# A change to a kernel

A Trainium2 kernel in raw Bass. Each change is traced through the code before it is run; then its result is given, and at the end why.

## The inputs

The reference program's inputs, by name, type and shape:

~~~text
L0_attn_x: float32 [2, 512, 256]
L0_attn_Wq: float32 [3, 256, 256]
L0_attn_Wk: float32 [3, 256, 256]
L0_attn_Wv: float32 [3, 256, 256]
L0_attn_fc_w: float32 [256, 256]
L0_attn_fc_b: float32 [256]
L0_ffn_W_up: float32 [1024, 256]
L0_ffn_W_gate: float32 [1024, 256]
L0_ffn_W_down: float32 [256, 1024]
L1_attn_W_Q: float32 [16, 256, 128]
L1_attn_W_K: float32 [16, 256, 128]
L1_attn_W_V: float32 [16, 256, 128]
L1_attn_W_O: float32 [16, 128, 256]
L1_attn_b_Q: float32 [16, 128]
L1_attn_b_K: float32 [16, 128]
L1_attn_b_V: float32 [16, 128]
L1_attn_b_O: float32 [256]
L1_ffn_weight: float32 [256, 256]
L1_ffn_bias: float32 [256]
~~~

## The kernel

This version passes the check below. Parts that the changes do not touch are left out, as marked.

~~~python
from contextlib import ExitStack
import concourse.bass as bass
from concourse import mybir
F32 = mybir.dt.float32
F32R = mybir.dt.float32r
BF16 = mybir.dt.bfloat16
ALU = mybir.AluOpType
ACT = mybir.ActivationFunctionType
AX = mybir.AxisListType
RADD = bass.bass_isa.ReduceOp.add
P = 128
D = 256
KD = D // P
HALVES = 2
SEQ = 512
CT = SEQ // P
TILES = HALVES * CT
EPS = 1e-5
H0 = 3
WARM = 8
DE = 1024
ECH = DE // P
FFN_STEPS = HALVES * ECH
QUAD = P // 4
H1 = 16
DH = 128
PAIRS = H1 // 2
WINDOWS = 2 * H1
QSCALE = float(1.0 / (DH ** 0.5))
MASKED = 1e30
HIGHEST = 3.0e38
W_COLS = KD * 2 * DH
PACK = 4 * W_COLS + 6
QMAX = 127.0
QMIN = -128.0
ROUND = 1.5 * 2.0 ** 23
def build(nc, x, wq0, wk0, wv0, fcT, fcb, wupT, wgateT, wdownT, pack1, bo1, qw, qb, out):
    ctx = ExitStack()
    with ctx:
        def sb(name, shape, dt=F32, where=ctx):
            return where.enter_context(nc.sbuf_tensor(name, shape, dt))
        def sem(name):
            return ctx.enter_context(nc.semaphore(name))
        X = sb("X", [P, TILES, D])
        XN = sb("XN", [P, CT, D])
        XT_hi = sb("XT_hi", [P, KD, HALVES * SEQ], F32R)
        XT_lo = sb("XT_lo", [P, KD, HALVES * SEQ], F32R)
        ident = sb("ident", [P, P])
        ident_b = sb("ident_b", [P, P], BF16)
        ones = sb("ones", [P, P])
        causal = sb("causal", [P, SEQ])
        neg_half = sb("neg_half", [P, CT])
        table = sb("table", [P, 1])
# ... lines 54 to 107 left out
        BT = [sb(f"BT{i}", [P, CT, 2, P], F32, memb) for i in range(2)]
        MV = [sb(f"MV{i}", [P, CT, 2, P], F32, memb) for i in range(2)]
# ... lines 110 to 113 left out
        XQT = sb("XQT", [P, TILES, KD, P], BF16)
        OUT = sb("OUT", [P, TILES, D])
# ... lines 116 to 121 left out
        SM = sb("SM", [P, 2, SEQ])
        PR = sb("PR", [P, CT, SEQ])
# ... lines 124 to 126 left out
        SIL = sb("SIL", [P, 3, SEQ], F32, memf)
        HID = sb("HID", [P, 3, SEQ], F32, memf)
# ... lines 129 to 143 left out
        bank = [ctx.enter_context(nc.psum_tensor(f"bank{i}", [P, 512], F32)) for i in range(8)]
        ld_x = [sem(f"ld_x{b}") for b in range(HALVES)]
        ld_qk0 = [sem(f"ld_qk0_{h}") for h in range(H0)]
        ld_v0 = [sem(f"ld_v0_{h}") for h in range(H0)]
        ld_fc, ld_bias, ld_qw = sem("ld_fc"), sem("ld_bias"), sem("ld_qw")
        warm_set = sem("warm_set")
        ld_w = [sem(f"ld_w{i}") for i in range(3)]
        ld_pack = sem("ld_pack")
        st_out = sem("st_out")
        table_set = sem("table_set")
        pool_step, consts, masks = sem("pool_step"), sem("consts"), sem("masks")
        ln_stats, ln_aggr, ln_var = sem("ln_stats"), sem("ln_aggr"), sem("ln_var")
        ln_rstd, ln_norm = sem("ln_rstd"), sem("ln_norm")
        xt_psum, xt_hi, xt_lo = sem("xt_psum"), sem("xt_hi"), sem("xt_lo")
        x_biased, x_added = sem("x_biased"), sem("x_added")
        qw_step, qw_diag = sem("qw_step"), sem("qw_diag")
        qw_psum, qw_done = sem("qw_psum"), sem("qw_done")
        pj0_psum, pj0_hi, pj0_done = sem("pj0_psum"), sem("pj0_hi"), sem("pj0_done")
        s0_psum, s0_max, s0_exp = sem("s0_psum"), sem("s0_max"), sem("s0_exp")
        e0_hi, e0_lo, r0 = sem("e0_hi"), sem("e0_lo"), sem("r0")
        o0_psum = sem("o0_psum")
        t_abs, t_sum, t_step, t_neg, t_ready = (sem(n) for n in ("t_abs", "t_sum", "t_step", "t_neg", "t_ready"))
        up_psum, gate_psum, silu_done, prod_done = (sem(n) for n in ("up_psum", "gate_psum", "silu_done", "prod_done"))
        hid_hi, hid_lo, down_done = sem("hid_hi"), sem("hid_lo"), sem("down_done")
        wa_hi, wa_dve, wa_pool = sem("wa_hi"), sem("wa_dve"), sem("wa_pool")
        wb_dve, wb_pool, bv_ready = sem("wb_dve"), sem("wb_pool"), sem("bv_ready")
        pj_psum, pj_hi, pj_lo = sem("pj_psum"), sem("pj_hi"), sem("pj_lo")
        s_psum, s_max, s_exp, s_rec, p_norm = (sem(n) for n in ("s_psum", "s_max", "s_exp", "s_rec", "p_norm"))
        t_psum, pt_hi, t_free = sem("t_psum"), sem("pt_hi"), sem("t_free")
        bt_zero, bt_done = sem("bt_zero"), sem("bt_done")
        moved = [sem(f"moved{i}") for i in range(2)]
        mv_hi, mv_lo = sem("mv_hi"), sem("mv_lo")
        z_psum, z_hi, z_free = sem("z_psum"), sem("z_hi"), sem("z_free")
        o_psum, o_free = sem("o_psum"), sem("o_free")
        q_absmax, q_scale, q_inv, q_clip, q_round = (
            sem(n) for n in ("q_absmax", "q_scale", "q_inv", "q_clip", "q_round"))
        q_ready, qt_psum, qt_done, y_psum = (sem(n) for n in ("q_ready", "qt_psum", "qt_done", "y_psum"))
        y_scaled, y_weighted = sem("y_scaled"), sem("y_weighted")
        y_product = sem("y_product")
        y_done = sem("y_done")
        block = ctx.enter_context(nc.Block())
        def steps(text):
            return [(step[0], int(step[1])) for step in text.split()]
        FIRST_MOVED, LAST_MOVED = 1, WINDOWS - 7
        STEADY_PE = steps("T0 T1 S0 O0 S1 Q0 S2 K1 S3 B0 V2")
        STEADY_ACT = steps("T0 T1 W2 S0 C2 C3 S1 Q0 S2 K1 S3 B0")
        STEADY_DVE = steps("T0 T1 S0 W2 O0 S1 Q0 S2 R0 K1 S3 R1 U2 B0 U3")
        EVEN_PE = steps("T0 T1 S0 O0 T2 T3 S1 Q0 S2 O1 K1 A0 S3 V2")
        EVEN_ACT = steps("T0 T1 W2 S0 T2 T3 S1 Q0 S2 K1 A0 S3")
        EVEN_DVE = steps("T0 T1 S0 W2 O0 T2 T3 S1 Q0 S2 O1 R0 K1 S3 A0 R1")
        ODD_PE = steps("T0 T1 S0 Q0 T2 T3 S1 S2 K1 A0 S3 V2")
        ODD_ACT = steps("T0 T1 W2 S0 Q0 T2 T3 S1 S2 K1 A0 S3")
        PE_ORDER = {w: STEADY_PE for w in range(2, LAST_MOVED + 1)} | {
            0: steps("T0 T1 S0 T2 T3 S1 Q0 S2 K1 A0 S3 V2"),
            1: steps("T0 T1 S0 S1 Q0 S2 K1 S3 V2"),
            WINDOWS - 6: steps("T0 T1 S0 O0 S1 T2 Q0 S2 T3 K1 S3 B0 V2 A0"),
            WINDOWS - 5: EVEN_PE,
            WINDOWS - 4: EVEN_PE,
            WINDOWS - 3: ODD_PE,
            WINDOWS - 2: steps("T0 T1 S0 S1 O0 S2 T2 T3 S3 O1"),
            WINDOWS - 1: steps("T0 T1 B0 T2 A0 T3 O0 A1 O1 I0 I1")}
        ACT_ORDER = {w: STEADY_ACT for w in range(2, LAST_MOVED + 1)} | {
# ... lines 206 to 213 left out
        DVE_ORDER = {w: STEADY_DVE for w in range(2, LAST_MOVED)} | {
# ... lines 215 to 223 left out
        ORDERS = {"pe": PE_ORDER, "act": ACT_ORDER, "dve": DVE_ORDER}
        HALF_OF = [b for _ in range(PAIRS - 2) for b in range(HALVES)] + [0, 0, 1, 1]
        PAIR_OF = [p for p in range(PAIRS - 2) for _ in range(HALVES)] + [PAIRS - 2, PAIRS - 1] * 2
        FIRST_GROUP = [PAIR_OF.index(p) for p in range(PAIRS)]
        def place(w):
            return PAIR_OF[w // 2], HALF_OF[w // 2], w % 2
        def loads_v(w):
            return w % 2 == 0 and w // 2 + 1 in FIRST_GROUP[1:]
        def loads_o(w):
            return PAIRS - 1 if w == WINDOWS - 6 else PAIR_OF[w // 2 + 1] if loads_v(w) and w < WINDOWS - 8 else 0
        def loads_k(w):
            return w % 2 == 1 and (w + 3) // 2 in FIRST_GROUP[1:]
        def by_dma(w):
            return FIRST_MOVED <= w <= LAST_MOVED
        def moved_windows(w):
            return max(0, min(w, LAST_MOVED + 1) - FIRST_MOVED)
        def turns(w):
            return CT * w - 2 * moved_windows(w)
        def out_part(w, c):
            if w > LAST_MOVED + 2:
                return w // 2 - (w < WINDOWS - 1), c
            if w == LAST_MOVED + 2:
                return w // 2 - 1, c
            return (w - 3) // 2 if w % 2 else (w - 4) // 2, 1 - w % 2
        def window_work(engine, w):
            for kind, c in ORDERS[engine][w]:
                if w <= 2 and kind == "O":
                    continue
                yield kind, c
        def stage_refill(w):
            return 1 if w == 0 else PAIR_OF[w // 2 + 1] + 1 if loads_v(w) and w < WINDOWS - 8 else 0
        LN_BANKS = {0: (0, 1), 1: (0, 1), 2: (0, 1), 3: (0, 1), 4: (0, 1), 5: (6, 7)}
        GF_USES = 2 * H0
        def y_use(s, j):
            return GF_USES + (j if s == 0 else 2 + 6 * (s - 1) + CT + j)
        def v_use(s, m):
            return GF_USES + 2 + 6 * s + m
        def pj0_bank(use):
            return bank[3 + use % 3]
        QUANTISED = ((0, CT), (CT, CT + 2), (CT + 2, TILES))
        Y_BANKS = (1, 0, 1, 0, 2, 1, 3, 0)
        def q_bank(t, n=1):
            k = (0, 1, 6, 4)[t // 2]
            return bank[k][:].bitcast(BF16)[:, t % 2 * D:(t % 2 + n) * D]
        GROUPS = ((0, CT), (CT, CT + 2), (CT + 2, TILES))
        def out_bank(g, r):
            last_groups = {WINDOWS // 2 - 2: 0, WINDOWS // 2 - 1: 5}
            return bank[last_groups.get(g, 7) if r == 1 else 7]
        def split_mm(pe, dst, a_hi, a_lo, b_hi, b_lo, first, last, share=False):
            pe.matmul(dst, a_hi, b_hi, start=first, stop=False, skip_group_check=share)
            pe.matmul(dst, a_hi, b_lo, start=False, stop=False, skip_group_check=share)
            return pe.matmul(dst, a_lo, b_hi, start=False, stop=last, skip_group_check=share)
        def half_cols(b, c=0, n=CT):
            return slice(b * SEQ + c * P, b * SEQ + (c + n) * P)
        @block.sync
        def _(sp):
            for h in range(H0):
                sp.dma_start(Wk_sb[:, KD * h:KD * (h + 1), :],
                             wk0[h].rearrange("(k p) e -> p k e", p=P)).then_inc(ld_qk0[h], 16)
            sp.dma_start(X[:, 0:CT, :], x[0].rearrange("(c p) d -> p c d", p=P)).then_inc(ld_x[0], 16)
            for h in range(H0):
                sp.dma_start(Wv_sb[:, KD * h:KD * (h + 1), :],
                             wv0[h].rearrange("(k p) e -> p k e", p=P)).then_inc(ld_v0[h], 16)
            sp.dma_start(X[:, CT:TILES, :], x[1].rearrange("(c p) d -> p c d", p=P)).then_inc(ld_x[1], 16)
            for dst, row in ((fcb_bc, fcb), (bo_bc, bo1), (qb_bc, qb)):
                sp.dma_start(dst[:], row.rearrange("(a d) -> a d", a=1).to_broadcast([P, D])).then_inc(ld_bias, 16)
            sp.dma_start(qw_sb[:], qw.rearrange("(k p) d -> p k d", p=P)).then_inc(ld_qw, 16)
            for i, w in enumerate((wupT, wgateT)):
                sp.dma_start(wraw[:, i, :].rearrange("p (k e) -> p k e", k=KD),
                             w.rearrange("(k p) e -> p k e", p=P)).then_inc(ld_w[i], 16)
            sp.dma_start(wraw[:, 2, :].rearrange("p (k d) -> p k d", k=ECH),
                         wdownT.rearrange("(k p) d -> p k d", p=P)).then_inc(ld_w[2], 16)
            sp.dma_start(stage[:], pack1[0]).then_inc(ld_pack, 16)
            sp.wait_ge(bt_zero, 1)
            for w in range(FIRST_MOVED, LAST_MOVED + 1):
                sp.wait_ge(bt_done, 2 * moved_windows(w + 1))
                if w >= FIRST_MOVED + 2:
                    sp.wait_ge(mv_lo, 2 * moved_windows(w - 1))
                for j in range(CT):
                    for i in range(CT):
                        sp.dma_start(MV[w % 2][j * QUAD:(j + 1) * QUAD, :, :, i * QUAD:(i + 1) * QUAD],
                                     BT[w % 2][i * QUAD:(i + 1) * QUAD, :, :, j * QUAD:(j + 1) * QUAD]
                                     ).then_inc(moved[w % 2], 16)
            stores = ((y_done, CT, *GROUPS[0]), (y_done, CT + 2, *GROUPS[1]), (y_done, TILES, *GROUPS[2]))
            for ready, count, t0, t1 in stores:
                sp.wait_ge(ready, count)
                rows = slice(t0 % CT * P, (t0 % CT + t1 - t0) * P)
                sp.dma_start(out[t0 // CT, rows, :].rearrange("(c p) d -> p c d", p=P),
                             OUT[:, t0:t1, :]).then_inc(st_out, 16)
            sp.wait_ge(st_out, 16 * len(stores))
        @block.tensor
        def _(pe):
            def layernorm_turn(k):
                b = k % 2
                b0, b1 = LN_BANKS[k]
                for c in range(CT):
                    pe.wait_ge(ln_norm, CT * k + c + 1)
                    for j, bk in enumerate((b0, b1)):
                        mm = pe.transpose(bank[bk][:, c * P:(c + 1) * P], XN[:, c, j * P:(j + 1) * P], ident[:])
                mm.then_inc(xt_psum, 1)
            pe.wait_ge(warm_set, 1)
            for _ in range(WARM):
                pe.matmul(bank[0][:, 0:P], ones[:], ones[:], start=True, stop=True)
            for g in range(GF_USES):
                h = g % H0
                if g < H0:
                    pe.wait_ge(ld_qk0[h], 32)
                else:
                    pe.wait_ge(ld_v0[h], 16)
# ... lines 333 to 347 left out
            def int8_weights():
                pe.wait_ge(qw_diag, 1)
                for j in range(KD):
                    mm = pe.matmul(bank[6][:, j * P:(j + 1) * P], ones[:], diag[:, j, :], start=True, stop=True)
                mm.then_inc(qw_psum, 1)
                pe.wait_ge(qw_diag, 2)
                turned = bank[7][:].bitcast(BF16)
                for o in range(KD):
                    for d in range(KD):
                        mm = pe.transpose(turned[:, d * D + o * P:d * D + (o + 1) * P],
                                          wq_b[:, o, d * P:(d + 1) * P], ident_b[:])
                mm.then_inc(qw_psum, 1)
            def project_y(s):
                b, h = divmod(s, H0)
                pe.wait_ge(xt_lo, 2 * (b + 1))
                for j in range(KD):
                    use = y_use(s, j)
                    pe.wait_ge(pj0_done, use - 2)
                    for k in range(KD):
                        mm = split_mm(pe, pj0_bank(use)[:], GF_hi[:, h, k, j * P:(j + 1) * P],
                                      GF_lo[:, h, k, j * P:(j + 1) * P], XT_hi[:, k, half_cols(b)],
                                      XT_lo[:, k, half_cols(b)], k == 0, k == KD - 1)
                    mm.then_inc(pj0_psum, 1)
            def scores0(s, m):
                b, h = divmod(s, H0)
                i = CT * s + m
                if i >= 3:
                    pe.wait_ge(s0_exp, i - 2)
                if i == 2 * CT:
                    pe.wait_ge(xt_lo, 4)
                for k in range(KD):
                    mm = split_mm(pe, bank[i % 3][:], XT_hi[:, k, half_cols(b, m, 1)], XT_lo[:, k, half_cols(b, m, 1)],
                                  Y_hi[:, k, :], Y_lo[:, k, :], k == 0, k == KD - 1)
                mm.then_inc(s0_psum, 1)
            def values0(s, m):
                b, h = divmod(s, H0)
                use = v_use(s, m)
                pe.wait_ge(pj0_done, use - 2)
                for k in range(KD):
                    mm = split_mm(pe, pj0_bank(use)[:, 0:D], XT_hi[:, k, half_cols(b, m, 1)],
                                  XT_lo[:, k, half_cols(b, m, 1)], GF_hi[:, H0 + h, k, :], GF_lo[:, H0 + h, k, :],
                                  k == 0, k == KD - 1)
                mm.then_inc(pj0_psum, 1)
# ... lines 391 to 443 left out
            def down(q):
                b, e = divmod(q, ECH)
                pe.wait_ge(hid_lo, q + 1)
                if e == 0:
                    pe.wait_ge(x_added, CT * (HALVES + b))
                for c in range(CT):
                    dst = bank[6 + c // 2][:, (c % 2) * D:(c % 2 + 1) * D]
                    pe.matmul(dst, HID_hi[:, q % 3, c * P:(c + 1) * P], T_down[:, e, :],
                              start=(e == 0 and c % 2 == 0), stop=False, skip_group_check=True)
                    mm = pe.matmul(dst, HID_lo[:, q % 3, c * P:(c + 1) * P], T_down[:, e, :],
                                   start=False, stop=(e == ECH - 1), skip_group_check=True)
                mm.then_inc(down_done, 1)
# ... lines 456 to 464 left out
            def project_qk(w, which):
                p, b, h = place(w)
                if 3 * w + which >= 2:
                    pe.wait_ge(pj_lo, 3 * w + which - 1)
                for k in range(KD):
                    cols = slice(h * DH, (h + 1) * DH)
                    mm = split_mm(pe, bank[(3 * w + which) % 2][:], W_hi[p % 2][:, which, k, cols],
                                  W_lo[p % 2][:, which, k, cols], XT_hi[:, k, half_cols(b)],
                                  XT_lo[:, k, half_cols(b)], k == 0, k == KD - 1)
                mm.then_inc(pj_psum, 1)
            def project_v(w):
                p, b, part = place(w)
                pe.wait_ge(pj_lo, 3 * w + 1)
                for i in range(2):
                    c = 2 * part + i
                    for k in range(KD):
                        mm = split_mm(pe, bank[(3 * w + 2) % 2][:, i * 2 * DH:(i + 1) * 2 * DH],
                                      XT_hi[:, k, half_cols(b, c, 1)], XT_lo[:, k, half_cols(b, c, 1)],
                                      W_hi[p % 2][:, 2, k, :], W_lo[p % 2][:, 2, k, :], k == 0, k == KD - 1)
                mm.then_inc(pj_psum, 1)
            def scores(w, c):
# ... lines 486 to 491 left out
                dst = bank[2 + c % 2]
                cols = slice(c * P, (c + 1) * P)
                pe.matmul(dst[:, 0:n], Q_hi[:, slot, cols], K_hi[:, slot, 0:n], start=True, stop=False)
                pe.matmul(dst[:, 0:n], Q_hi[:, slot, cols], K_lo[:, slot, 0:n], start=False, stop=False)
                pe.matmul(dst[:, 0:n], Q_lo[:, slot, cols], K_hi[:, slot, 0:n], start=False,
                          stop=True).then_inc(s_psum, 1)
            def turn(w, c):
                pe.wait_ge(p_norm, 4 * w + c + 1)
                if w > 0 or c > 1:
                    pe.wait_ge(t_free, turns(w) + c - 1)
                for j in range(c + 1):
                    mm = pe.transpose(bank[4 + c % 2][:, j * P:(j + 1) * P], PR[:, c, j * P:(j + 1) * P], ident[:])
                mm.then_inc(t_psum, 1)
            def attend(w):
                g, h = divmod(w, 2)
                pe.wait_ge(t_free, turns(w + 1))
                if by_dma(w):
                    pe.wait_ge(mv_lo, 2 * moved_windows(w + 1))
                pe.wait_ge(z_free, w + 1)
                if h == 0:
                    pe.wait_ge(pj_lo, 6 * (g + 1))
                for j in range(CT):
                    q0 = j * P
                    v = (slice(None), CT * (g % 2) + j, slice(h * DH, (h + 1) * DH))
                    mm = split_mm(pe, bank[6][:, q0:SEQ], V_hi[v], V_lo[v], PT_hi[w % 2][:, j, q0:SEQ],
                                  PT_lo[w % 2][:, j, q0:SEQ],
                                  j == 0, j == CT - 1, share=True)
                mm.then_inc(z_psum, 1)
            def attend_half(r):
                w = WINDOWS - 1
                g, h = divmod(w, 2)
                pe.wait_ge(t_free, turns(w) + 2 + 2 * r)
                for j in range(2 * r + 2):
                    cols = slice(max(2 * r, j) * P, 2 * (r + 1) * P)
                    v = (slice(None), CT * (g % 2) + j, slice(h * DH, (h + 1) * DH))
                    mm = split_mm(pe, bank[2 + r][:, cols], V_hi[v], V_lo[v], PT_hi[w % 2][:, j, cols],
                                  PT_lo[w % 2][:, j, cols],
                                  j == 0, j == 2 * r + 1, share=True)
                mm.then_inc(z_psum, 1)
            def project_out(g, r):
# ... lines 532 to 539 left out
                for i in range(2):
                    cols = slice((2 * r + i) * P, (2 * r + i + 1) * P)
                    for h in range(2):
                        mm = split_mm(pe, out_bank(g, r)[:, i * D:(i + 1) * D], Z_hi[g % 2][:, h, cols], Z_lo[g % 2][:, h, cols],
                                      WO_hi[p % 2][:, h, :], WO_lo[p % 2][:, h, :], h == 0, h == 1)
                mm.then_inc(o_psum, 1)
            def int8_turn(t0, t1):
                for t in range(t0, t1):
                    pe.wait_ge(q_ready, t + 1)
                    for k in range(KD):
                        mm = pe.transpose(q_bank(t)[:, k * P:(k + 1) * P], XQ_b[:, t, k * P:(k + 1) * P], ident_b[:])
                    mm.then_inc(qt_psum, 1)
            def int8_product(t0, t1):
                for t in range(t0, t1):
                    pe.wait_ge(qt_done, CT if t < CT else t + 1)
                    if t >= 2:
                        pe.wait_ge(y_scaled, min(t - 1, CT))
                    for k in range(KD):
                        mm = pe.matmul(bank[Y_BANKS[t]][:, 0:D], XQT[:, t, k, :], wqT[:, k, :],
                                       start=(k == 0), stop=(k == KD - 1))
                    mm.then_inc(y_psum, 1)
            def window(w):
                p = PAIR_OF[w // 2]
                for kind, c in window_work("pe", w):
                    if kind == "T":
                        turn(w, c)
                    elif kind == "S":
                        scores(w + 1, c)
                    elif kind == "A" and w < WINDOWS - 1:
                        attend(w)
                    elif kind == "A":
                        attend_half(c)
                    elif kind == "B":
                        attend(w - 1)
                    elif kind == "V":
                        pe.wait_ge(wa_pool, 2 * PAIR_OF[w // 2 + 1] + 2)
                        project_v(w + 2)
                    elif kind == "O":
                        project_out(*out_part(w, c))
                    elif kind in "QK":
                        q = PAIR_OF[w // 2 + 1]
                        pe.wait_ge(wa_dve, 2 * q + 1 + c)
                        if kind == "K":
                            pe.wait_ge(wa_pool, 2 * q + 1)
                        elif w == 0:
                            pe.wait_ge(z_free, 1)
                            pe.wait_ge(o_free, 1)
                        project_qk(w + 2, c)
                    elif kind == "I" and c == 0:
                        int8_turn(0, CT)
                    elif kind == "I":
                        int8_product(0, CT)
# ... lines 592 to 613 left out
        def _(act):
# ... lines 615 to 618 left out
            def layernorm_hi(k):
                b = k % 2
                act.wait_ge(xt_psum, k + 1)
                for j, bk in enumerate(LN_BANKS[k]):
                    act.copy(XT_hi[:, j, half_cols(b)], bank[bk][:]).then_inc(xt_hi, 1)
# ... lines 624 to 629 left out
            def y_hi(s):
                for j in range(KD):
                    use = y_use(s, j)
                    act.wait_ge(pj0_psum, use + 1)
                    act.copy(Y_hi[:, j, :], pj0_bank(use)[:]).then_inc(pj0_hi, 1)
            y_hi(0)
            for s in range(HALVES * H0):
                def exp0(m):
                    i = CT * s + m
                    act.wait_ge(s0_max, i + 1)
                    if s > 0:
                        act.wait_ge(e0_lo, CT * (s - 1) + m + 1)
                    act.activation(E0[:, m, :], bank[i % 3][:], ACT.Exp, bias=nmax0[:, m:m + 1], scale=1.0,
                                   accum_out=sum0[:, m:m + 1]).then_inc(s0_exp, 1)
                def e_hi(m):
                    act.wait_ge(s0_exp, CT * s + m + 1)
                    act.copy(E0_hi[:, m, :], E0[:, m, :]).then_inc(e0_hi, 1)
                def v_hi(m):
                    use = v_use(s, m)
                    act.wait_ge(pj0_psum, use + 1)
                    act.wait_ge(r0, CT * s + m + 1)
                    act.activation(V0_hi[:, m, :], pj0_bank(use)[:, 0:D], ACT.Copy,
                                   scale=rec0[:, m:m + 1]).then_inc(pj0_hi, 1)
# ... lines 653 to 674 left out
            def silu(q):
                act.wait_ge(up_psum, q + 1)
                if q >= 3:
                    act.wait_ge(prod_done, q - 2)
                act.activation(SIL[:, q % 3, :], bank[2 + q % 2][:], ACT.Silu, scale=tscale[:, 0:1]).then_inc(silu_done, 1)
            def hidden_hi(q):
                act.wait_ge(prod_done, q + 1)
                if q >= 3:
                    act.wait_ge(down_done, q - 2)
                act.copy(HID_hi[:, q % 3, :], HID[:, q % 3, :]).then_inc(hid_hi, 1)
# ... lines 685 to 693 left out
                    layernorm_hi(3)
                if q == FFN_STEPS - 2:
                    layernorm_hi(4)
            act.wait_ge(table_set, 1)
            act.activation(table[:], neg_half[:, 0:1], ACT.Exp)
            hidden_hi(FFN_STEPS - 1)
            def project_hi(w, which):
                p, b, h = place(w)
                act.wait_ge(pj_psum, 3 * w + which + 1)
                src = bank[(3 * w + which) % 2][:]
                if which == 2:
                    t0 = CT * (w // 2 % 2) + 2 * h
                    ins = act.copy(V_hi[:, t0:t0 + 2, :].rearrange("p t e -> p (t e)"), src)
                else:
                    dst = (Q_hi, K_hi)[which][:, w % 2, :]
                    ins = act.activation(dst, src, ACT.Identity, bias=bqk[p % 2][:, 2 * which + h:2 * which + h + 1],
                                         scale=1.0)
                ins.then_inc(pj_hi, 1)
            def exp1(w, c):
                act.wait_ge(s_max, 4 * w + c + 1)
                act.activation(PR[:, c, 0:(c + 1) * P], SM[:, c % 2, 0:(c + 1) * P], ACT.Exp,
                               bias=nmax1[:, c:c + 1], scale=-1.0, accum_out=sum1[:, c:c + 1]).then_inc(s_exp, 1)
            def probs_hi(w, c):
                act.wait_ge(t_psum, turns(w) + c + 1)
                act.copy(PT_hi[w % 2][:, 0:c + 1, c * P:(c + 1) * P],
                         bank[4 + c % 2][:, 0:(c + 1) * P].rearrange("p (j q) -> p j q", q=P)).then_inc(pt_hi, 1)
            def moved_hi(w, c):
                if c == 2:
                    act.wait_ge(moved[w % 2], 256 * ((w - FIRST_MOVED) // 2 + 1))
                act.copy(PT_hi[w % 2][:, 0:c + 1, c * P:(c + 1) * P], MV[w % 2][:, 0:c + 1, c - 2, :]).then_inc(mv_hi, 1)
            def z_high(w):
                p, b, h = place(w)
                g = w // 2
                act.wait_ge(z_psum, w + 1)
                act.activation(Z_hi[g % 2][:, h, :], bank[6][:], ACT.Identity, bias=bv[p % 2][:, h:h + 1],
                               scale=1.0).then_inc(z_hi, 1)
            def z_high_half(r):
                p, b, h = place(WINDOWS - 1)
                g = WINDOWS // 2 - 1
                cols = slice(2 * r * P, 2 * (r + 1) * P)
                act.wait_ge(z_psum, WINDOWS + r)
                act.activation(Z_hi[g % 2][:, h, cols], bank[2 + r][:, cols], ACT.Identity, bias=bv[p % 2][:, h:h + 1],
                               scale=1.0).then_inc(z_hi, 1)
            def quantised(g):
                t0, t1 = QUANTISED[g]
                act.wait_ge(q_round, g + 1)
                for t in range(t0, t1, 2):
                    act.activation(XQ_b[:, t:t + 2, :], XQ2[:, t % CT:t % CT + 2, :], ACT.Copy, bias=-ROUND,
                                   scale=1.0).then_inc(q_ready, 2)
            def int8_turned(g):
                for t in range(*QUANTISED[g], 2):
                    act.wait_ge(qt_psum, t + 2)
                    act.copy(XQT[:, t:t + 2, :, :].rearrange("p t k n -> p (t k n)"), q_bank(t, 2)).then_inc(qt_done, 2)
            act.wait_ge(wa_dve, 2)
            for which in range(3):
                project_hi(0, which)
            exp1(0, 0)
# ... lines 751 to 755 left out
            def refill(p):
                act.wait_ge(wb_dve, p)
                act.wait_ge(wb_pool, p)
                act.dma_start(stage[:], pack1[p]).then_inc(ld_pack, 16)
            def scale_tokens():
                act.wait_ge(q_scale, 1)
                for t in range(CT):
                    act.wait_ge(y_psum, t + 1)
                    act.activation(OUT[:, t, :], bank[Y_BANKS[t]][:, 0:D], ACT.Copy,
                                   scale=xs[:, t:t + 1]).then_inc(y_scaled, 1)
            def window(w):
                p = PAIR_OF[w // 2]
                for kind, c in window_work("act", w):
                    if kind == "T":
                        probs_hi(w, c)
                    elif kind == "S":
                        exp1(w + 1, c)
                    elif kind == "A" and w < WINDOWS - 1:
                        act.wait_ge(bv_ready, p + 1)
                        z_high(w)
                    elif kind == "C":
                        moved_hi(w - 1, c)
                    elif kind == "A":
                        z_high_half(c)
                    elif kind == "B":
                        z_high(w - 1)
                    elif kind in "QK":
                        act.wait_ge(wa_dve, 2 * PAIR_OF[w // 2 + 1] + 1 + c)
                        project_hi(w + 2, c)
                    elif kind == "W":
                        if w == 0:
                            layernorm_hi(5)
                        project_hi(w + 1, c)
                        if w > 0 and stage_refill(w - 1):
                            refill(stage_refill(w - 1))
                    elif kind == "X":
                        quantised(0)
                    elif kind == "I" and c == 0:
                        int8_turned(0)
                    elif kind == "I":
                        scale_tokens()
# ... lines 797 to 802 left out
        def _(pool):
# ... lines 804 to 814 left out
            def rstd(k, c0=0, c1=CT):
                pool.wait_ge(ln_var, k + 1 + (c0 > 0))
                pool.tensor_tensor(ln_rs[:, c0:c1], ln_ve[:, c0:c1], neg_half[:, c0:c1], ALU.pow).then_inc(ln_rstd, 1)
            def add_bias(k, bias, c0=0, c1=CT):
                b = k % 2
                pool.wait_ge(ln_norm, CT * k + c1)
                for c in range(c0, c1):
                    t = CT * b + c
                    pool.tensor_tensor(X[:, t, :], X[:, t, :], bias[:], ALU.add).then_inc(x_biased, 1)
# ... lines 824 to 837 left out
            def split_a(p, i):
                pool.wait_ge(wa_hi, 3 * p + i + 1)
                pool.tensor_tensor(W_lo[p % 2][:, i, :, :].rearrange("p k e -> p (k e)"),
                                   stage[:, i * W_COLS:(i + 1) * W_COLS],
                                   W_hi[p % 2][:, i, :, :].rearrange("p k e -> p (k e)"), ALU.subtract).then_inc(wa_pool, 1)
            def split_b(p):
                pool.wait_ge(wb_dve, p + 1)
                pool.tensor_tensor(WO_lo[p % 2][:].rearrange("p h o -> p (h o)"), stage[:, 3 * W_COLS:4 * W_COLS],
                                   WO_hi[p % 2][:].rearrange("p h o -> p (h o)"), ALU.subtract).then_inc(wb_pool, 1)
            for q in range(FFN_STEPS):
                pool.wait_ge(hid_hi, q + 1)
                if q >= 3:
                    pool.wait_ge(down_done, q - 2)
                pool.tensor_tensor(HID_lo[:, q % 3, :], HID[:, q % 3, :], HID_hi[:, q % 3, :],
                                   ALU.subtract).then_inc(hid_lo, 1)
                if q == 1:
                    rstd(3)
                if q in (4, 5):
                    split_a(0, q - 3)
                if q == ECH + 3:
                    rstd(4)
                if q >= FFN_STEPS - CT:
                    add_bias(4, bo_bc, q - FFN_STEPS + CT, q - FFN_STEPS + CT + 1)
            def normalise(w, part):
                pool.wait_ge(s_rec, 2 * w + part + 1)
                if part == 0:
                    pool.tensor_tensor(PR[:, 0, 0:P], PR[:, 0, 0:P], rec1[:, 0:1].to_broadcast([P, P]),
                                       ALU.mult).then_inc(p_norm, 1)
                    for c in range(1, CT - 1):
                        pool.tensor_scalar(PR[:, c, 0:(c + 1) * P], PR[:, c, 0:(c + 1) * P], rec1[:, c:c + 1], 1.0,
                                           ALU.mult, ALU.mult).then_inc(p_norm, 1)
                else:
                    pool.tensor_tensor(PR[:, CT - 1, 0:P], PR[:, CT - 1, 0:P],
                                       rec1[:, CT - 1:CT].to_broadcast([P, P]), ALU.mult)
                    pool.tensor_scalar(PR[:, CT - 1, P:SEQ], PR[:, CT - 1, P:SEQ], rec1[:, CT - 1:CT], 1.0,
                                       ALU.mult, ALU.mult).then_inc(p_norm, 1)
            def moved_low(w):
                for c in range(2, CT):
                    pool.wait_ge(mv_hi, 2 * moved_windows(w) + c - 1)
                    pool.tensor_tensor(PT_lo[w % 2][:, 0:c + 1, c * P:(c + 1) * P], MV[w % 2][:, 0:c + 1, c - 2, :],
                                       PT_hi[w % 2][:, 0:c + 1, c * P:(c + 1) * P], ALU.subtract).then_inc(mv_lo, 1)
            def window(w):
                if loads_v(w):
                    split_a(PAIR_OF[(w + 2) // 2], 2)
                if loads_o(w):
                    split_b(loads_o(w))
                if by_dma(w - 1):
                    moved_low(w - 1)
                normalise(w + 1, 0)
                normalise(w + 1, 1)
                if w == WINDOWS - 4:
                    rstd(6)
                if loads_k(w):
                    split_a(PAIR_OF[(w + 3) // 2], 1)
            pool.wait_ge(down_done, FFN_STEPS)
            for turned in BT:
                last = pool.memset(turned[:, CT - 1, 0, :], 0.0)
            last.then_inc(bt_zero, 1)
            rstd(5)
            normalise(0, 0)
            normalise(0, 1)
            add_bias(5, bo_bc)
            split_b(0)
            for w in range(WINDOWS - 1):
                window(w)
            add_bias(6, qb_bc)
            rstd(7, 0, 2)
            rstd(7, 2, CT)
            for t in range(CT):
                pool.wait_ge(y_scaled, t + 1)
                pool.tensor_tensor(OUT[:, t, :], OUT[:, t, :], ws_bc[:], ALU.mult).then_inc(y_weighted, 1)
# ... lines 909 to 911 left out
        def _(dve):
            def ln_statistics(k, c0=0, c1=CT):
                b = k % 2
                for c in range(c0, c1):
                    dve.bn_stats(ln_st[:, c, :], X[:, CT * b + c, :]).then_inc(ln_stats, 1)
            def ln_variance(k, c0=0, c1=CT):
                dve.wait_ge(ln_stats, CT * k + c1)
                for c in range(c0, c1):
                    dve.bn_aggr(ln_mv[:, c, :], ln_st[:, c, :]).then_inc(ln_aggr, 1)
                dve.wait_ge(ln_aggr, CT * k + c1)
                dve.tensor_scalar(ln_ve[:, c0:c1], ln_mv[:, c0:c1, 1], EPS, None, ALU.add).then_inc(ln_var, 1)
            def ln_normalise(k, c0=0, c1=CT, part=0):
                b = k % 2
                dve.wait_ge(ln_rstd, k + 1 + part)
                for c in range(c0, c1):
                    dve.tensor_scalar(XN[:, c, :], X[:, CT * b + c, :], ln_mv[:, c, 0:1], ln_rs[:, c:c + 1],
                                      ALU.subtract, ALU.mult).then_inc(ln_norm, 1)
            def layernorm_lo(k, signals=(xt_lo, xt_lo)):
                b = k % 2
                for j, bk in enumerate(LN_BANKS[k]):
                    dve.wait_ge(xt_hi, 2 * k + j + 1)
                    dve.tensor_tensor(XT_lo[:, j, half_cols(b)], bank[bk][:], XT_hi[:, j, half_cols(b)],
                                      ALU.subtract).then_inc(signals[j], 1)
            def int8_weights(step):
# ... lines 936 to 938 left out
                elif step == 1:
# ... lines 940 to 943 left out
                    for k in range(KD):
                        last = dve.tensor_scalar(diag[:, k, :], ident[:], qws[:, k:k + 1], None, ALU.mult)
                    last.then_inc(qw_diag, 1)
                elif step == 2:
                    dve.wait_ge(qw_step, 3)
# ... lines 949 to 951 left out
                elif step == 3:
                    dve.wait_ge(qw_step, 5)
                    dve.tensor_scalar(qw_sb[:], qw_sb[:], QMIN, ROUND, ALU.max, ALU.add).then_inc(qw_step, 1)
                    dve.wait_ge(qw_step, 6)
                    dve.tensor_scalar(wq_b[:], qw_sb[:], ROUND, None, ALU.subtract).then_inc(qw_diag, 1)
                else:
                    dve.wait_ge(qw_psum, 1)
# ... lines 959 to 982 left out
            def y_low(s):
                for j in range(KD):
                    use = y_use(s, j)
                    acts[0] += 1
                    dve.wait_ge(pj0_hi, acts[0])
                    dve.tensor_tensor(Y_lo[:, j, :], pj0_bank(use)[:], Y_hi[:, j, :],
                                      ALU.subtract).then_inc(pj0_done, 1)
            def max0(s, m):
                i = CT * s + m
                dve.wait_ge(s0_psum, i + 1)
                dve.tensor_reduce(nmax0[:, m:m + 1], bank[i % 3][:], AX.X, ALU.max, negate=True).then_inc(s0_max, 1)
            def after_exp0(s, m):
                i = CT * s + m
                dve.wait_ge(s0_exp, i + 1)
                dve.reciprocal(rec0[:, m:m + 1], sum0[:, m:m + 1]).then_inc(r0, 1)
            def v_low(s, m):
                use = v_use(s, m)
                acts[0] += 1
                dve.wait_ge(pj0_hi, acts[0])
                dve.scalar_tensor_tensor(V0_lo[:, m, :], pj0_bank(use)[:, 0:D], rec0[:, m:m + 1], V0_hi[:, m, :],
                                         ALU.mult, ALU.subtract).then_inc(pj0_done, 1)
            def ternary_abs(i):
                dve.wait_ge(ld_w[i], 16)
                dve.tensor_reduce(w_abs[:, i:i + 1], wraw[:, i, :], AX.X, ALU.add,
                                  apply_absolute_value=True).then_inc(t_abs, 1)
            def ternary_scales():
                dve.wait_ge(t_sum, 1)
                dve.tensor_scalar(tscale[:], w_sum[:], 1.0 / (DE * D), 1e-8, ALU.mult, ALU.add).then_inc(t_step, 1)
                dve.wait_ge(t_step, 1)
                dve.tensor_scalar(thalf[:], tscale[:], 0.5, None, ALU.mult)
                dve.tensor_scalar(tnhalf[:], tscale[:], -0.5, None, ALU.mult)
                dve.tensor_scalar(gdscale[:], tscale[:, 1:2], tscale[:, 2:3], None, ALU.mult).then_inc(t_step, 1)
            def ternary(i, dst):
                dve.wait_ge(t_step, 2)
                if i > 0:
                    dve.wait_ge(t_ready, i)
                dve.tensor_scalar(tneg[:], wraw[:, i, :], tnhalf[:, i:i + 1], None, ALU.is_lt).then_inc(t_neg, 1)
                dve.wait_ge(t_neg, i + 1)
                dve.scalar_tensor_tensor(dst, wraw[:, i, :], thalf[:, i:i + 1], tneg[:], ALU.is_gt,
                                         ALU.subtract).then_inc(t_ready, 1)
            def add_half(b, stage_no, scalar=None):
                if stage_no == 0:
                    dve.wait_ge(x_biased, CT * (b + 1))
                for c in range(CT):
                    t = CT * b + c
                    src = bank[6 + c // 2][:, (c % 2) * D:(c % 2 + 1) * D]
                    if scalar is None:
                        dve.tensor_tensor(X[:, t, :], src, X[:, t, :], ALU.add).then_inc(x_added, 1)
                    else:
                        dve.scalar_tensor_tensor(X[:, t, :], src, scalar, X[:, t, :], ALU.mult,
                                                 ALU.add).then_inc(x_added, 1)
                dve.wait_ge(x_added, CT * (HALVES * stage_no + b + 1))
# ... lines 1035 to 1055 left out
            for s in range(HALVES * H0):
# ... lines 1057 to 1086 left out
                if s == H0 - 1:
                    dve.wait_ge(o0_psum, 1)
                    add_half(0, 0)
            def load_a(p, part):
                raw = stage[:, part * W_COLS:(part + 1) * W_COLS]
                high = W_hi[p % 2][:, part, :, :].rearrange("p k e -> p (k e)")
                low = W_lo[p % 2][:, part, :, :].rearrange("p k e -> p (k e)")
                b0 = 4 * W_COLS + 2 * part
                if part == 0:
                    dve.wait_ge(ld_pack, 16 * p + 16)
                    dve.tensor_scalar(high, raw, -QSCALE, None, ALU.mult).then_inc(wa_hi, 1)
                    dve.tensor_scalar(bqk[p % 2][:, 0:2], stage[:, b0:b0 + 2], -QSCALE, None, ALU.mult)
                    dve.wait_ge(wa_hi, 3 * p + 1)
                    dve.scalar_tensor_tensor(low, raw, -QSCALE, high, ALU.mult, ALU.subtract).then_inc(wa_dve, 1)
                elif part == 1:
                    dve.tensor_copy(high, raw).then_inc(wa_hi, 1)
                    dve.tensor_copy(bqk[p % 2][:, 2:4], stage[:, b0:b0 + 2]).then_inc(wa_dve, 1)
                else:
                    dve.tensor_copy(high, raw).then_inc(wa_hi, 1)
            def load_bv(p):
                dve.wait_ge(ld_pack, 16 * p + 16)
                dve.tensor_copy(bv[p % 2][:], stage[:, 4 * W_COLS + 4:4 * W_COLS + 6]).then_inc(bv_ready, 1)
            def load_b(p):
                dve.tensor_copy(WO_hi[p % 2][:].rearrange("p h o -> p (h o)"),
                                stage[:, 3 * W_COLS:4 * W_COLS]).then_inc(wb_dve, 1)
# ... lines 1112 to 1151 left out
                    ins = dve.tensor_tensor(low, src, high, ALU.subtract)
                else:
                    hi, lo = ((Q_hi, Q_lo), (K_hi, K_lo))[which]
                    ins = dve.scalar_tensor_tensor(lo[:, w % 2, :], src, bqk[p % 2][:, 2 * which + h:2 * which + h + 1],
                                                   hi[:, w % 2, :], ALU.add, ALU.subtract)
                ins.then_inc(pj_lo, 1)
            def max1(w, c):
                dve.wait_ge(masks, 1)
                dve.wait_ge(s_psum, 4 * w + c + 1)
                if not (isinstance(w, int) and w == 0 and c < 2):
                    dve.wait_ge(s_exp, 4 * w + c - 1)
                n = (c + 1) * P
                dve.tensor_tensor_reduce(SM[:, c % 2, 0:n], bank[2 + c % 2][:, 0:n], causal[:, SEQ - n:SEQ], 1.0,
                                         HIGHEST, ALU.add, ALU.min, nmax1[:, c:c + 1]).then_inc(s_max, 1)
            def recip1(w, part):
                c0, c1 = ((0, CT - 1), (CT - 1, CT))[part]
                dve.wait_ge(s_exp, 4 * w + c1)
                dve.reciprocal(rec1[:, c0:c1], sum1[:, c0:c1]).then_inc(s_rec, 1)
            def probs_lo(w, c):
                dve.wait_ge(pt_hi, turns(w) + c + 1)
                dve.tensor_tensor(PT_lo[w % 2][:, 0:c + 1, c * P:(c + 1) * P],
                                  bank[4 + c % 2][:, 0:(c + 1) * P].rearrange("p (j q) -> p j q", q=P),
                                  PT_hi[w % 2][:, 0:c + 1, c * P:(c + 1) * P], ALU.subtract).then_inc(t_free, 1)
            def turn_blocks(w, c):
                dve.wait_ge(p_norm, 4 * w + c + 1)
                if c == 2:
                    dve.wait_ge(bt_zero, 1)
                    if w >= FIRST_MOVED + 2:
                        dve.wait_ge(moved[w % 2], 256 * ((w - FIRST_MOVED) // 2))
                dve.transpose(BT[w % 2][:, 0:c + 1, c - 2, :],
                              PR[:, c, 0:(c + 1) * P].rearrange("p (j q) -> p j q", q=P)).then_inc(bt_done, 1)
            def z_low(w):
                p, b, h = place(w)
                g = w // 2
                dve.wait_ge(z_hi, w + 1)
                dve.scalar_tensor_tensor(Z_lo[g % 2][:, h, :], bank[6][:], bv[p % 2][:, h:h + 1], Z_hi[g % 2][:, h, :], ALU.add,
                                         ALU.subtract).then_inc(z_free, 1)
            def z_low_half(r):
                p, b, h = place(WINDOWS - 1)
                g = WINDOWS // 2 - 1
                cols = slice(2 * r * P, 2 * (r + 1) * P)
                dve.wait_ge(z_hi, WINDOWS + r)
                dve.scalar_tensor_tensor(Z_lo[g % 2][:, h, cols], bank[2 + r][:, cols], bv[p % 2][:, h:h + 1],
                                         Z_hi[g % 2][:, h, cols], ALU.add, ALU.subtract).then_inc(z_free, 1)
            def add_out(g, r):
                dve.wait_ge(o_psum, 2 * g + r + 1)
                rows = X[:, CT * HALF_OF[g] + 2 * r:CT * HALF_OF[g] + 2 * r + 2, :].rearrange("p t d -> p (t d)")
                dve.tensor_tensor(rows, out_bank(g, r)[:], rows, ALU.add).then_inc(o_free, 1)
            project_lo(0, 0)
            project_lo(0, 1)
            dve.wait_ge(down_done, FFN_STEPS)
            add_half(1, 1, gdscale[:, 0:1])
            max1(0, 0)
            max1(0, 1)
            project_lo(0, 2)
            ln_statistics(5)
            ln_variance(5)
# ... lines 1209 to 1216 left out
            def token_absmax(g):
                t0, t1 = GROUPS[g]
                dve.wait_ge(ln_norm, CT * 6 + t1)
                dve.tensor_reduce(xam[:, t0:t1], XN[:, t0 % CT:t0 % CT + t1 - t0, :], AX.X, ALU.max,
                                  apply_absolute_value=True).then_inc(q_absmax, 1)
            def token_scale(g):
                t0, t1 = GROUPS[g]
                dve.wait_ge(q_absmax, g + 1)
                dve.tensor_scalar(xs[:, t0:t1], xam[:, t0:t1], 1.0 / QMAX, 1e-12, ALU.mult, ALU.max).then_inc(q_scale, 1)
            def token_inverse(g):
                t0, t1 = GROUPS[g]
                dve.wait_ge(q_scale, g + 1)
                dve.reciprocal(xinv[:, t0:t1], xs[:, t0:t1]).then_inc(q_inv, 1)
            def clip_above(g):
                dve.wait_ge(q_inv, g + 1)
                if g == 1:
                    dve.wait_ge(q_round, 1)
                for t in range(*GROUPS[g]):
                    c = t % CT
                    last = dve.tensor_scalar(XQ1[:, c, :], XN[:, c, :], xinv[:, t:t + 1], QMAX, ALU.mult, ALU.min)
                last.then_inc(q_clip, 1)
            def clip_below(g):
                t0, t1 = GROUPS[g]
                c = slice(t0 % CT, t0 % CT + t1 - t0)
                dve.wait_ge(q_clip, g + 1)
                if g == 1:
                    dve.wait_ge(q_ready, CT)
                dve.tensor_scalar(XQ2[:, c, :], XQ1[:, c, :], QMIN, ROUND, ALU.max, ALU.add).then_inc(q_round, 1)
            def dequantise(g):
                for t in range(*GROUPS[g]):
                    dve.wait_ge(y_psum, t + 1)
                    dve.scalar_tensor_tensor(OUT[:, t, :], bank[Y_BANKS[t]][:, 0:D], xs[:, t:t + 1], ws_bc[:],
                                             ALU.mult, ALU.mult).then_inc(y_product, 1)
            def finish(g):
                for t in range(*GROUPS[g]):
                    dve.wait_ge(*((y_weighted, t + 1) if t < CT else (y_product, t + 1 - CT)))
                    dve.wait_ge(x_biased, 2 * TILES + t + 1)
                    dve.tensor_tensor(OUT[:, t, :], OUT[:, t, :], X[:, t, :], ALU.add).then_inc(y_done, 1)
            b0_quantise = (token_absmax, token_scale, token_inverse, clip_above, clip_below)
            def window(w):
                for kind, c in window_work("dve", w):
                    if kind == "T":
                        probs_lo(w, c)
                    elif kind == "S":
                        max1(w + 1, c)
                        if c == 1 and w == 0:
                            load_bv(0)
                            load_b(0)
                        if c == 2 and loads_k(w):
                            load_a(PAIR_OF[(w + 3) // 2], 0)
                    elif kind == "R":
                        recip1(w + 1, c)
                    elif kind == "U":
                        turn_blocks(w + 1, c)
                    elif kind == "A" and w < WINDOWS - 1:
                        z_low(w)
                    elif kind == "A":
                        z_low_half(c)
                    elif kind == "B":
                        z_low(w - 1)
                    elif kind == "O":
                        if w == 3:
                            dve.wait_ge(x_biased, 2 * TILES)
                        add_out(*out_part(w, c))
                    elif kind in "QK":
                        project_lo(w + 2, c)
                    elif kind == "W":
                        if w == 0:
                            layernorm_lo(5, (z_free, o_free))
                        project_lo(w + 1, c)
                        if loads_v(w):
                            load_a(PAIR_OF[w // 2 + 1], 2)
                    elif kind == "L" and c < 2:
                        dve.wait_ge(o_free, WINDOWS - 4 + c)
                        ln_statistics(6, 2 * c, 2 * c + 2)
                    elif kind == "L":
                        ln_variance(6)
                    elif kind == "N":
                        ln_normalise(6, c, c + 1)
                    elif kind == "X":
                        b0_quantise[c](0)
                    if (kind, c) == ("S", 1) and loads_o(w):
                        load_bv(loads_o(w))
                        load_b(loads_o(w))
                if loads_k(w):
                    load_a(PAIR_OF[(w + 3) // 2], 1)
# ... lines 1303 to 1330 left out
def kernel(**inputs):
# ... lines 1332 to 1334 left out
    def arr(name):
        return np.ascontiguousarray(inputs[name])
    def by_pair(w):
        w = w.reshape(PAIRS, 2, KD, P, DH).transpose(0, 3, 2, 1, 4)
        return w.reshape(PAIRS, P, W_COLS)
# ... lines 1340 to 1353 left out
    aps = [nc.dram_tensor(n, a.shape, mybir.dt.from_np(a.dtype), kind="ExternalInput").ap() for n, a in arrays.items()]
    out = nc.dram_tensor("out", (HALVES, SEQ, D), F32, kind="ExternalOutput").ap()
# ... lines 1356 to 1358 left out
~~~

## The check

Each version is built for the chip and then run in the instruction-level simulator with its race detector on. The run must end, and the outputs must be finite and agree with the reference within bounds. A version can fail by a data race, a semaphore race, a deadlock, NaN or inf, wrong values, a read of memory that it has not written, or a refusal by the build. The simulator fills memory that was never written with NaN and refuses most reads of bytes that still belong to an earlier tile.

## Change 1, to the kernel above

~~~diff
--- before.py
+++ after.py
@@ -22,6 +22,7 @@
 ECH = DE // P
 FFN_STEPS = HALVES * ECH
 QUAD = P // 4
+MOVES = 16 * 12
 H1 = 16
 DH = 128
 PAIRS = H1 // 2
@@ -172,7 +173,7 @@
         t_psum, pt_hi, t_free = sem("t_psum"), sem("pt_hi"), sem("t_free")
         bt_zero, bt_done = sem("bt_zero"), sem("bt_done")
         moved = [sem(f"moved{i}") for i in range(2)]
-        mv_hi, mv_lo = sem("mv_hi"), sem("mv_lo")
+        mv_diag, mv_hi, mv_lo = sem("mv_diag"), sem("mv_hi"), sem("mv_lo")
         z_psum, z_hi, z_free = sem("z_psum"), sem("z_hi"), sem("z_free")
         o_psum, o_free = sem("o_psum"), sem("o_free")
         q_absmax, q_scale, q_inv, q_clip, q_round = (
@@ -301,6 +302,8 @@
                     sp.wait_ge(mv_lo, 2 * moved_windows(w - 1))
                 for j in range(CT):
                     for i in range(CT):
+                        if i == j:
+                            continue
                         sp.dma_start(MV[w % 2][j * QUAD:(j + 1) * QUAD, :, :, i * QUAD:(i + 1) * QUAD],
                                      BT[w % 2][i * QUAD:(i + 1) * QUAD, :, :, j * QUAD:(j + 1) * QUAD]
                                      ).then_inc(moved[w % 2], 16)
@@ -719,7 +722,8 @@
                          bank[4 + c % 2][:, 0:(c + 1) * P].rearrange("p (j q) -> p j q", q=P)).then_inc(pt_hi, 1)
             def moved_hi(w, c):
                 if c == 2:
-                    act.wait_ge(moved[w % 2], 256 * ((w - FIRST_MOVED) // 2 + 1))
+                    act.wait_ge(moved[w % 2], MOVES * ((w - FIRST_MOVED) // 2 + 1))
+                    act.wait_ge(mv_diag, CT * moved_windows(w + 1))
                 act.copy(PT_hi[w % 2][:, 0:c + 1, c * P:(c + 1) * P], MV[w % 2][:, 0:c + 1, c - 2, :]).then_inc(mv_hi, 1)
             def z_high(w):
                 p, b, h = place(w)
@@ -871,12 +875,20 @@
                                        rec1[:, CT - 1:CT].to_broadcast([P, P]), ALU.mult)
                     pool.tensor_scalar(PR[:, CT - 1, P:SEQ], PR[:, CT - 1, P:SEQ], rec1[:, CT - 1:CT], 1.0,
                                        ALU.mult, ALU.mult).then_inc(p_norm, 1)
+            def move_diagonal(w):
+                pool.wait_ge(bt_done, 2 * moved_windows(w + 1))
+                for i in range(CT):
+                    part = (slice(i * QUAD, (i + 1) * QUAD), slice(None), slice(None), slice(i * QUAD, (i + 1) * QUAD))
+                    pool.tensor_copy(MV[w % 2][part], BT[w % 2][part]).then_inc(mv_diag, 1)
+                    pool.wait_ge(mv_diag, CT * moved_windows(w) + i + 1)
             def moved_low(w):
                 for c in range(2, CT):
                     pool.wait_ge(mv_hi, 2 * moved_windows(w) + c - 1)
                     pool.tensor_tensor(PT_lo[w % 2][:, 0:c + 1, c * P:(c + 1) * P], MV[w % 2][:, 0:c + 1, c - 2, :],
                                        PT_hi[w % 2][:, 0:c + 1, c * P:(c + 1) * P], ALU.subtract).then_inc(mv_lo, 1)
             def window(w):
+                if by_dma(w):
+                    move_diagonal(w)
                 if loads_v(w):
                     split_a(PAIR_OF[(w + 2) // 2], 2)
                 if loads_o(w):
@@ -1177,7 +1189,8 @@
                 if c == 2:
                     dve.wait_ge(bt_zero, 1)
                     if w >= FIRST_MOVED + 2:
-                        dve.wait_ge(moved[w % 2], 256 * ((w - FIRST_MOVED) // 2))
+                        dve.wait_ge(moved[w % 2], MOVES * ((w - FIRST_MOVED) // 2))
+                        dve.wait_ge(mv_diag, CT * moved_windows(w - 1))
                 dve.transpose(BT[w % 2][:, 0:c + 1, c - 2, :],
                               PR[:, c, 0:(c + 1) * P].rearrange("p (j q) -> p j q", q=P)).then_inc(bt_done, 1)
             def z_low(w):
~~~

### Trace

1. The hunks in order.
- Constant `MOVES = 16 * 12` = 192.
- New semaphore `mv_diag`.
- Sync loop: DMAs with `i == j` are skipped; touches `MV[w % 2]`, `BT[w % 2]`, `moved[w % 2]`.
- `moved_hi`: wait on `moved` uses `MOVES`; new wait `mv_diag >= CT * moved_windows(w + 1)`.
- Pool `move_diagonal(w)`: waits `bt_done`, four `tensor_copy` from `BT` to `MV`, each incrementing `mv_diag`, each followed by a wait; called first in Pool's `window(w)` when `by_dma(w)`.
- `turn_blocks`: wait on `moved` uses `MOVES`; new wait `mv_diag >= CT * moved_windows(w - 1)`.

2. Numbers. `FIRST_MOVED` = 1, `LAST_MOVED` = 32 − 7 = 25, so `moved_windows(w)` = 0 for w ≤ 1, w − 1 for w up to 26. `QUAD` = 32, `CT` = 4.

3. Does `moved` still reach its waits? 16 − 4 = 12 DMAs per window, 16 each: 192. Windows 1, 3, … use `moved[1]`. `moved_hi(1, 2)` waits 192, `moved_hi(3, 2)` 384, `moved_hi(25, 2)` 192 × 13, and 13 odd windows run. `turn_blocks(3, 2)` waits 192 × 1, the DMAs of window 1. The Trainium skill, DMA: Bandwidth & Descriptors, warns that a count can be filled early when a later DMA on the same semaphore is in flight. The DMAs of w + 2 wait `sp.wait_ge(mv_lo, 2 * moved_windows(w - 1))` taken at w + 2, which follows `moved_hi(w)`; they also wait `bt_done` of w + 2, which follows the wait in `turn_blocks`. No later DMA can feed either wait.

4. Are the copies legal and complete? `part` covers partitions 32i to 32i + 31, free dims 4 × 2 × 32, fp32, SBUF on both sides, same partitions in and out. GpSimd touches no PSUM. The four copies are the four skipped (i, i) blocks, so `MV` is written in full; they are disjoint from the twelve DMA blocks. The read includes `BT[:, 3, 0, :]`, written by `pool.memset(turned[:, CT - 1, 0, :], 0.0)`; it is ordered through `bt_zero`, awaited in `turn_blocks` at c == 2, and then `bt_done`.

5. Counts of `mv_diag`. `move_diagonal(1)` raises it to 1..4 with waits `4 * 0 + i + 1`; window 13 raises it to 49..52; window 25 to 97..100. `moved_hi(w, 2)` waits 4w: 4 at w = 1, 100 at w = 25. `turn_blocks(w, 2)` waits 4(w − 2): the copies that read the same `BT` buffer two windows earlier. Each copy completes before the next is issued, so every value has one meaning.

6. Does `move_diagonal(w)` overwrite `MV[w % 2]` under readers of window w − 2? The readers are `moved_hi(w - 2, ·)` on ScalarE and `moved_low(w - 2)` on Pool. Pool runs `moved_low(w - 2)` in its `window(w - 1)`, and its waits on `mv_hi` cover both ScalarE copies. For `moved_low` itself, the sync queue has `sp.wait_ge(mv_lo, 2 * moved_windows(w - 1))`; `move_diagonal` has no such wait, and the Trainium skill, GPSIMD Engine Reference, states that consecutive Pool instructions are not a barrier. The order must come through the one wait, `pool.wait_ge(bt_done, 2 * moved_windows(w + 1))`.

7. What does that `bt_done` value carry? It is 2w, reached by `turn_blocks(w, 3)`, step `U3` of DVE window w − 1. `STEADY_DVE` ends `R1 U2 B0 U3`. `B0` is `z_low(w - 2)`, waiting `z_hi >= w - 1`. That comes from `z_high(w - 2)`, waiting `z_psum >= w - 1`, which comes from `attend(w - 2)`. `attend` has `pe.wait_ge(mv_lo, 2 * moved_windows(w + 1))`, at argument w − 2 equal to 2(w − 2): both instructions of `moved_low(w - 2)` complete. For w = 3: `attend(1)` waits `mv_lo >= 2`, `z_low(1)` waits `z_hi >= 2`, `U3` follows, `bt_done` = 6. For w = 25: DVE window 24 is steady (`range(2, LAST_MOVED)` ends at 24), `mv_lo >= 46`. The chain of semaphores orders the overwrite. Windows 1 and 2 are first uses of each `MV` buffer under this name; they follow the same `bt_done` wait as the DMAs they replace, and the allocation `memb` is left out.

8. Does `moved_low(w)` read the diagonal blocks after they land? It waits `mv_hi >= 2 * moved_windows(w) + c - 1`, from `moved_hi(w, c)`, which at c == 2 waited on `mv_diag`; Pool also waited on `mv_diag` itself after each copy. `moved_hi(w, 3)` stands behind that wait on ScalarE's queue.

9. Can the new Pool wait close a cycle? Pool stops at the head of `window(w)` until DVE `U3` of window w − 1. What that needs from Pool: `p_norm >= 4w + 4` from `normalise(w, 1)`, and `mv_lo` from `moved_low(w - 2)`, both in Pool's `window(w - 1)`. DVE steps `W2 Q0 K1` of window w − 1 need PE projections: `project_v(w)` from PE window w − 2, and `Q0`, `K1` with `q = PAIR_OF[(w - 1) // 2 + 1]`, `K1` waiting `wa_pool >= 2q + 1`.

10. When does Pool give 2q + 1? `FIRST_GROUP` = 0, 2, 4, 6, 8, 10, 12, 13. `loads_k` holds at w = 1, 5, 9, 13, 17, 21, 23; `loads_v` at w = 2, 6, 10, 14, 18, 22, 24. Pair 1: `split_a(1, 1)` ends Pool window 1 (value 3), first needed by PE `K1` of window 2. `split_a(1, 2)` in Pool window 2 (value 4) is needed by `V2`, the last step of PE window 2, and now stands behind DVE `U3` of window 1, which needs nothing of PE window 2. Pair 7: value 15 ends Pool window 23, needed by PE `K1` of window 24; value 16 in Pool window 24, needed by `V2` of window 24. `split_b` feeds `project_out`, whose waits are left out; an `O0` in window w − 1 serves group (w − 4) // 2 or earlier, whose pair was split in an earlier Pool window (pair 1: window 2, first used for group 2 in window 7).

11. The new waits on the other engines. ScalarE window w + 1 step `C2` waits on `move_diagonal(w)`, which depends on DVE window w − 1 only. DVE `U2` in window w − 1 waits on `move_diagonal(w - 2)`, which precedes the `normalise(w, 0)` it already waits for. ScalarE and DVE window w − 1 waits on `refill` use `wb_pool` from the window before. DVE orders for windows 0 and 1 are left out; the sync queue's `bt_done` waits for w = 1, 2 are the same values.

12. Neighbours. The removed DMAs carry no waits of their own. After the copies come `split_a`, `split_b`, `moved_low`, each behind the last `mv_diag` wait.

13. Weighing. Counts agree, coverage of `MV` is full, and no cycle forms in the printed orders. The riskiest new access is the Pool write into `MV[w % 2]` without a wait on `mv_lo`; it is closed by `pe.wait_ge(mv_lo, 2 * moved_windows(w + 1))` in `attend`, carried through `z_psum`, `z_hi` and `B0` before `U3` to `bt_done`. The version should pass.

Verdict before the run: it passes the check (chance of passing: 82 in 100).

### Result

The version passed the check.

## Why change 1 passed

A near version failed with a data race:

~~~text
RaceCondition: Serialization hazard (Pool instruction with Q7 core 0 reading SBUF partitions 32-47 then Pool instruction with Q7 core 2 reading SBUF partitions 32-47): the earlier instruction is Pool instruction #94 and engine Pool is only synchronized with Pool instructions through #92 when the current instruction issues; two Q7 cores both reading, or both writing, the same 16 SBUF partitions at the same time can corrupt data and hang the Pool engine (seen on trn2 hardware). Make the Pool engine wait for the earlier instruction's completion before it issues the current one.
Earlier instruction:
[cut]
~~~

From that version to this one:

~~~diff
--- before.py
+++ after.py
@@ -724,5 +724,5 @@
                 if c == 2:
                     act.wait_ge(moved[w % 2], MOVES * ((w - FIRST_MOVED) // 2 + 1))
-                    act.wait_ge(mv_diag, moved_windows(w + 1))
+                    act.wait_ge(mv_diag, CT * moved_windows(w + 1))
                 act.copy(PT_hi[w % 2][:, 0:c + 1, c * P:(c + 1) * P], MV[w % 2][:, 0:c + 1, c - 2, :]).then_inc(mv_hi, 1)
             def z_high(w):
@@ -880,6 +880,6 @@
                 for i in range(CT):
                     part = (slice(i * QUAD, (i + 1) * QUAD), slice(None), slice(None), slice(i * QUAD, (i + 1) * QUAD))
-                    last = pool.tensor_copy(MV[w % 2][part], BT[w % 2][part])
-                last.then_inc(mv_diag, 1)
+                    pool.tensor_copy(MV[w % 2][part], BT[w % 2][part]).then_inc(mv_diag, 1)
+                    pool.wait_ge(mv_diag, CT * moved_windows(w) + i + 1)
             def moved_low(w):
                 for c in range(2, CT):
@@ -1191,5 +1191,5 @@
                     if w >= FIRST_MOVED + 2:
                         dve.wait_ge(moved[w % 2], MOVES * ((w - FIRST_MOVED) // 2))
-                        dve.wait_ge(mv_diag, moved_windows(w - 1))
+                        dve.wait_ge(mv_diag, CT * moved_windows(w - 1))
                 dve.transpose(BT[w % 2][:, 0:c + 1, c - 2, :],
                               PR[:, c, 0:(c + 1) * P].rearrange("p (j q) -> p j q", q=P)).then_inc(bt_done, 1)
~~~

The weak place is Pool's own queue. Each copy in `move_diagonal` covers 32 partitions from 32i, and Q7 cores are counted from the operand's start partition. Copy i = 1 therefore reads partitions 32-47 on core 0, while a 128-partition Pool instruction reads them on core 2. The deciding rule comes from the message: two cores both reading, or both writing, the same 16 partitions at once can corrupt data and hang Pool, so Pool must wait for the earlier instruction to complete. The hazard is real on trn2.

The near version had only `last.then_inc(mv_diag, 1)` and no Pool wait. Its #94 is likely copy i = 1 of `move_diagonal(1)`. The later instruction is likely the first `tensor_tensor` of `normalise(2, 0)`, since window 1 runs no `split_a`, `split_b` or `moved_low` between them.

`pool.wait_ge(mv_diag, CT * moved_windows(w) + i + 1)` closes it: values 1 to 4 in window 1, so every copy completes before the next Pool instruction issues. The wait after i = 0 likely also covers the reverse order, `split_a(1, 1)` at the end of window 1 followed by copy i = 1 of `move_diagonal(2)`. A single wait after the last copy is not run. The simulator pass settles nothing about the chip.

The trace in hindsight. The trace missed the real risk: it never considered which core serves the 32-partition copies, and step 13 ranked the `MV` overwrite as riskiest. Steps 5 and 12 decided the case, by noting the wait after each copy.

Step 12 is false for window 1: "After the copies come `split_a`, `split_b`, `moved_low`"; there `normalise(2, 0)` follows. Step 11, "ScalarE and DVE window w − 1 waits on `refill`", is loosely worded, not false: `refill` and its `wb_pool` wait run on ScalarE alone, and DVE waits on it only through `ld_pack` in `load_a` and `load_bv`.

Steps 7 (`memb`), 10 (`project_out`, DVE window 1) and 11 (DVE windows 0 and 1) rested on left-out lines. The pass settles, for the simulator, that no cycle forms there and that the `MV` overwrite of step 7 is ordered.

To carry over. When a change adds Pool instructions whose operands start at a partition other than 0, work out which Q7 core serves each 16 partitions in them and in the Pool instructions before and after. Where the cores differ, check that Pool waits for the earlier instruction's completion, reads against reads included.
